# Edge-count build: larger ScalarE share of the duplicate-key comparisons, and a new release condition for the key-row ring

A Trainium2 kernel in raw Bass, reviewed for correctness before it was run.

## The reference

~~~python
import numpy as np
import jax
import jax.numpy as jnp
def _softmax(x, axis=-1):
    return jax.nn.softmax(x, axis=axis)
def _gelu(x):
    return jax.nn.gelu(x, approximate=True)
def _silu(x):
    return jax.nn.silu(x)
def _sigmoid(x):
    return jax.nn.sigmoid(x)
def _layernorm(x, axis=-1, eps=1e-05):
    m = jnp.mean(x, axis=axis, keepdims=True)
    v = jnp.var(x, axis=axis, keepdims=True)
    return (x - m) / jnp.sqrt(v + eps)
def _scatter_add(tgt, idx, src, axis=0):
    return tgt.at[idx].add(src)
def _segment_sum(src, seg, n):
    return jax.ops.segment_sum(src, seg, n)
kernel_name = 'mk_gnn_resnorm_d4_gnn_r32_03b42f'
def setup_inputs(seed: int=0):
    np.random.seed(seed)
    _w = jnp.asarray
    def _rec_inputs():
        import jax
        import jax.numpy as jnp
        _gk = jax.random.key(seed)
        x = -0.0003713 + 1 * jax.random.normal(jax.random.fold_in(_gk, 1), (3125, 128), jnp.float32)
        _s = jax.random.randint(jax.random.fold_in(_gk, 2), (50000,), 0, 3125, jnp.int32)
        _d = jax.random.randint(jax.random.fold_in(_gk, 3), (50000,), 0, 3125, jnp.int32)
        _loop = jnp.arange(3125, dtype=jnp.int32)
        src = jnp.concatenate([_s, _d, _loop])
        dst = jnp.concatenate([_d, _s, _loop])
        _o = jnp.argsort(dst, stable=True)
        src = src[_o]
        dst = dst[_o]
        return (x, src, dst)
    x, src, dst = _rec_inputs()
    def _L0_gnn_setup():
        import jax, jax.numpy as jnp
        import numpy as np
        N_NODES = 3125
        key = jax.random.key(seed)
        k1, k2, k3, k4, k5 = jax.random.split(key, 5)
        in_dim, out_dim = (128, 128)
        x = jax.random.normal(k1, (N_NODES, in_dim), dtype=jnp.float32)
        edge_index = jax.random.randint(k2, (2, 18750), 0, N_NODES, dtype=jnp.int64)
        s = 1.0 / np.sqrt(in_dim)
        W_rel = jax.random.uniform(k3, (out_dim, in_dim), jnp.float32, -s, s)
        W_root = jax.random.uniform(k4, (out_dim, in_dim), jnp.float32, -s, s)
        b_rel = jax.random.uniform(k5, (out_dim,), jnp.float32, -s, s)
        return {'x': x, 'edge_index': edge_index, 'W_rel': W_rel, 'W_root': W_root, 'b_rel': b_rel}
    _L0_gnn_all = _L0_gnn_setup()
    _L0_gnn_in = {k: v for k, v in _L0_gnn_all.items() if k in ('W_rel', 'W_root', 'b_rel')}
    del _L0_gnn_all
    def _L1_gnn_setup():
        import jax, jax.numpy as jnp
        import numpy as np
        N_NODES = 3125
        N_EDGES = 50000
        D_IN = 128
        D_OUT = 128
        key = jax.random.key(seed)
        k1, k2, k3 = jax.random.split(key, 3)
        x = jax.random.normal(k1, (N_NODES, D_IN), dtype=jnp.float32)
        edge_index = jax.random.randint(k2, (2, N_EDGES), 0, N_NODES, dtype=jnp.int32)
        W = jax.random.normal(k3, (D_IN, D_OUT), dtype=jnp.float32) / np.sqrt(D_IN)
        b = jnp.zeros((D_OUT,), dtype=jnp.float32)
        return {'x': x, 'edge_index': edge_index, 'W': W, 'b': b}
    _L1_gnn_all = _L1_gnn_setup()
    _L1_gnn_in = {k: v for k, v in _L1_gnn_all.items() if k in ('W', 'b')}
    del _L1_gnn_all
    def _L2_gnn_setup():
        import jax, jax.numpy as jnp
        import numpy as np
        N_NODES = 50000
        D = 128
        N_EDGES = 25000
        def _gcn_layer(h, W, b, row, col, mask, n_nodes):
            h = h @ W.T + b
            deg = jax.ops.segment_sum(mask.astype(h.dtype), row, num_segments=n_nodes)
            deg_inv_sqrt = jnp.where(deg > 0, jax.lax.rsqrt(jnp.maximum(deg, 1.0)), 0.0)
            norm = deg_inv_sqrt[row] * deg_inv_sqrt[col] * mask.astype(h.dtype)
            msg = norm[:, None] * h[row]
            return jax.ops.segment_sum(msg, col, num_segments=n_nodes)
        key = jax.random.key(seed)
        ks = jax.random.split(key, 9)
        x = jax.random.normal(ks[0], (N_NODES, D), dtype=jnp.float32)
        edge_index = jax.random.randint(ks[1], (2, N_EDGES), 0, N_NODES, dtype=jnp.int64)
        lim = 1.0 / np.sqrt(D)
        params = {}
        for i in range(3):
            params[f'W{i}'] = jax.random.uniform(ks[2 + 2 * i], (D, D), jnp.float32, -lim, lim)
            params[f'b{i}'] = jax.random.uniform(ks[3 + 2 * i], (D,), jnp.float32, -lim, lim)
        return {'x': x, 'edge_index': edge_index, **params}
    _L2_gnn_all = _L2_gnn_setup()
    _L2_gnn_in = {k: v for k, v in _L2_gnn_all.items() if k in ('W0', 'b0', 'W1', 'b1', 'W2', 'b2')}
    del _L2_gnn_all
    def _L3_gnn_setup():
        import jax, jax.numpy as jnp
        import numpy as np
        import math
        N_NODES = 50000
        N_EDGES = 20000
        IN_FEATS = 128
        HEADS = 8
        OUT_FEATS = 16
        D_FF = 4 * IN_FEATS
        def layer_norm(x, g, b, eps=1e-05):
            mu = jnp.mean(x, axis=-1, keepdims=True)
            var = jnp.mean(jnp.square(x - mu), axis=-1, keepdims=True)
            return (x - mu) * jax.lax.rsqrt(var + eps) * g + b
        key = jax.random.key(seed)
        ks = jax.random.split(key, 10)
        s = 0.05
        return {'feat': jax.random.normal(ks[0], (N_NODES, IN_FEATS), jnp.float32), 'src': jax.random.randint(ks[1], (N_EDGES,), 0, N_NODES, jnp.int32), 'dst': jax.random.randint(ks[2], (N_EDGES,), 0, N_NODES, jnp.int32), 'Wq': jax.random.normal(ks[3], (IN_FEATS, HEADS * OUT_FEATS), jnp.float32) * s, 'Wk': jax.random.normal(ks[4], (IN_FEATS, HEADS * OUT_FEATS), jnp.float32) * s, 'Wv': jax.random.normal(ks[5], (IN_FEATS, HEADS * OUT_FEATS), jnp.float32) * s, 'ln1_g': jnp.ones((IN_FEATS,), jnp.float32), 'ln1_b': jnp.zeros((IN_FEATS,), jnp.float32), 'W1': jax.random.normal(ks[6], (IN_FEATS, D_FF), jnp.float32) * s, 'b1': jnp.zeros((D_FF,), jnp.float32), 'prelu_a': jnp.full((D_FF,), 0.25, jnp.float32), 'W2': jax.random.normal(ks[7], (D_FF, IN_FEATS), jnp.float32) * s, 'b2': jnp.zeros((IN_FEATS,), jnp.float32)}
    _L3_gnn_all = _L3_gnn_setup()
    _L3_gnn_in = {k: v for k, v in _L3_gnn_all.items() if k in ('Wq', 'Wk', 'Wv', 'ln1_g', 'ln1_b', 'W1', 'b1', 'prelu_a', 'W2', 'b2')}
    del _L3_gnn_all
    return {'x': x, 'src': src, 'dst': dst, 'L0_gnn_W_rel': _L0_gnn_in['W_rel'], 'L0_gnn_W_root': _L0_gnn_in['W_root'], 'L0_gnn_b_rel': _L0_gnn_in['b_rel'], 'L1_gnn_W': _L1_gnn_in['W'], 'L1_gnn_b': _L1_gnn_in['b'], 'L2_gnn_W0': _L2_gnn_in['W0'], 'L2_gnn_b0': _L2_gnn_in['b0'], 'L2_gnn_W1': _L2_gnn_in['W1'], 'L2_gnn_b1': _L2_gnn_in['b1'], 'L2_gnn_W2': _L2_gnn_in['W2'], 'L2_gnn_b2': _L2_gnn_in['b2'], 'L3_gnn_Wq': _L3_gnn_in['Wq'], 'L3_gnn_Wk': _L3_gnn_in['Wk'], 'L3_gnn_Wv': _L3_gnn_in['Wv'], 'L3_gnn_ln1_g': _L3_gnn_in['ln1_g'], 'L3_gnn_ln1_b': _L3_gnn_in['ln1_b'], 'L3_gnn_W1': _L3_gnn_in['W1'], 'L3_gnn_b1': _L3_gnn_in['b1'], 'L3_gnn_prelu_a': _L3_gnn_in['prelu_a'], 'L3_gnn_W2': _L3_gnn_in['W2'], 'L3_gnn_b2': _L3_gnn_in['b2']}
def reference(x, src, dst, L0_gnn_W_rel, L0_gnn_W_root, L0_gnn_b_rel, L1_gnn_W, L1_gnn_b, L2_gnn_W0, L2_gnn_b0, L2_gnn_W1, L2_gnn_b1, L2_gnn_W2, L2_gnn_b2, L3_gnn_Wq, L3_gnn_Wk, L3_gnn_Wv, L3_gnn_ln1_g, L3_gnn_ln1_b, L3_gnn_W1, L3_gnn_b1, L3_gnn_prelu_a, L3_gnn_W2, L3_gnn_b2):
    import jax
    import jax.numpy as jnp
    def _L0_gnn_ref(x, edge_index, W_rel, W_root, b_rel):
        import jax, jax.numpy as jnp
        import numpy as np
        N_NODES = 3125
        src, dst = (edge_index[0], edge_index[1])
        agg = jax.ops.segment_sum(x[src], dst, num_segments=N_NODES)
        out = agg @ W_rel.T + b_rel + x @ W_root.T
        return out
    def _L1_gnn_ref(x, edge_index, W, b):
        import jax, jax.numpy as jnp
        import numpy as np
        N_NODES = 3125
        N_EDGES = 50000
        D_IN = 128
        D_OUT = 128
        N = x.shape[0]
        src, dst = (edge_index[0], edge_index[1])
        loop = jnp.arange(N, dtype=src.dtype)
        src = jnp.concatenate([src, loop])
        dst = jnp.concatenate([dst, loop])
        deg = jax.ops.segment_sum(jnp.ones(dst.shape, dtype=x.dtype), dst, num_segments=N)
        deg_inv_sqrt = jax.lax.rsqrt(deg)
        norm = deg_inv_sqrt[src] * deg_inv_sqrt[dst]
        h = x @ W
        msg = h[src] * norm[:, None]
        out = jax.ops.segment_sum(msg, dst, num_segments=N)
        return jax.nn.relu(out + b)
    def _L2_gnn_ref(x, edge_index, W0, b0, W1, b1, W2, b2):
        import jax, jax.numpy as jnp
        import numpy as np
        N_NODES = 50000
        D = 128
        N_EDGES = 25000
        def _gcn_layer(h, W, b, row, col, mask, n_nodes):
            h = h @ W.T + b
            deg = jax.ops.segment_sum(mask.astype(h.dtype), row, num_segments=n_nodes)
            deg_inv_sqrt = jnp.where(deg > 0, jax.lax.rsqrt(jnp.maximum(deg, 1.0)), 0.0)
            norm = deg_inv_sqrt[row] * deg_inv_sqrt[col] * mask.astype(h.dtype)
            msg = norm[:, None] * h[row]
            return jax.ops.segment_sum(msg, col, num_segments=n_nodes)
        row, col = (edge_index[0], edge_index[1])
        mask = row != col
        h = x
        for W, b in ((W0, b0), (W1, b1), (W2, b2)):
            h_new = jax.nn.relu(_gcn_layer(h, W, b, row, col, mask, x.shape[0]))
            h = h + h_new
        return h
    def _L3_gnn_ref(feat, src, dst, Wq, Wk, Wv, ln1_g, ln1_b, W1, b1, prelu_a, W2, b2):
        import jax, jax.numpy as jnp
        import numpy as np
        import math
        N_NODES = 50000
        N_EDGES = 20000
        IN_FEATS = 128
        HEADS = 8
        OUT_FEATS = 16
        D_FF = 4 * IN_FEATS
        def layer_norm(x, g, b, eps=1e-05):
            mu = jnp.mean(x, axis=-1, keepdims=True)
            var = jnp.mean(jnp.square(x - mu), axis=-1, keepdims=True)
            return (x - mu) * jax.lax.rsqrt(var + eps) * g + b
        N = feat.shape[0]
        feat_c = jax.lax.stop_gradient(feat)
        q = (feat @ Wq).reshape(N, HEADS, OUT_FEATS)
        k = (feat_c @ Wk).reshape(N, HEADS, OUT_FEATS)
        v = (feat_c @ Wv).reshape(N, HEADS, OUT_FEATS)
        e = jnp.einsum('ehd,ehd->eh', k[src], q[dst]) / math.sqrt(OUT_FEATS * HEADS)
        m = jax.ops.segment_max(e, dst, num_segments=N)
        e_exp = jnp.exp(e - m[dst])
        denom = jax.ops.segment_sum(e_exp, dst, num_segments=N)
        a = e_exp / denom[dst]
        msg = v[src] * a[:, :, None]
        ft2 = jax.ops.segment_sum(msg, dst, num_segments=N)
        rst = ft2.reshape(feat.shape) + feat
        rst = layer_norm(rst, ln1_g, ln1_b)
        h = rst @ W1 + b1
        h = jnp.where(h >= 0, h, prelu_a * h)
        ffn = h @ W2 + b2
        rst = layer_norm(rst + ffn, ln1_g, ln1_b)
        return rst
    edge_index = jnp.stack([src, dst])
    x = _layernorm(x + _L0_gnn_ref(x, edge_index, L0_gnn_W_rel, L0_gnn_W_root, L0_gnn_b_rel), axis=-1)
    x = _layernorm(x + _L1_gnn_ref(x, edge_index, L1_gnn_W, L1_gnn_b), axis=-1)
    x = _layernorm(x + _L2_gnn_ref(x, edge_index, L2_gnn_W0, L2_gnn_b0, L2_gnn_W1, L2_gnn_b1, L2_gnn_W2, L2_gnn_b2), axis=-1)
    x = _layernorm(x + _L3_gnn_ref(x, src, dst, L3_gnn_Wq, L3_gnn_Wk, L3_gnn_Wv, L3_gnn_ln1_g, L3_gnn_ln1_b, L3_gnn_W1, L3_gnn_b1, L3_gnn_prelu_a, L3_gnn_W2, L3_gnn_b2), axis=-1)
    return x
_drawn_inputs = setup_inputs
def setup_inputs(seed=0):
    import zlib
    import numpy as np
    out = dict(_drawn_inputs(seed))
    spreads = {'L1_gnn_b': (0.0, 0.1),
     'L3_gnn_ln1_g': (1.0, 0.2),
     'L3_gnn_ln1_b': (0.0, 0.1),
     'L3_gnn_b1': (0.0, 0.1),
     'L3_gnn_prelu_a': (0.25, 0.6),
     'L3_gnn_b2': (0.0, 0.1)}
    factors = {'L0_gnn_b_rel': 2.787,
     'L2_gnn_b0': 3.089,
     'L2_gnn_b1': 2.734,
     'L2_gnn_b2': 3.235,
     'L3_gnn_Wq': 8.0,
     'L3_gnn_Wk': 8.0}
    for name, (base, spread) in spreads.items():
        noise = np.random.default_rng([zlib.crc32(name.encode()), seed]).standard_normal(out[name].shape)
        drawn = base * np.exp(spread * noise) if base else spread * noise
        out[name] = jnp.asarray(drawn.astype(out[name].dtype))
    for name, factor in factors.items():
        out[name] = (out[name] * factor).astype(out[name].dtype)
    return out
~~~

## The kernel before

This version passed the check below.

Parts that the change does not touch are left out, as marked.

~~~python
from contextlib import ExitStack
import concourse.bass as bass
import numpy as np
from concourse import mybir
ALU = mybir.AluOpType
ACT = mybir.ActivationFunctionType
AX_X = mybir.AxisListType.X
F32 = mybir.dt.float32
BF16 = mybir.dt.bfloat16
I32 = mybir.dt.int32
U32 = mybir.dt.uint32
N = 3125
D = 128
TP = 125
TILES = N // TP
UN = 5
TURNS = TILES // UN
E = 103125
CC = 15
GROUP = TP * CC
GROUPS = E // GROUP
PAIRS = CC * (CC - 1) // 2
SLOTS = 5
HEADS = 8
HD = D // HEADS
TERMS_Q = (1, 1, 2, 2, 1, 3)
TERMS_K = (1, 2, 1, 2, 3, 1)
KR = len(TERMS_Q) * HD
KM = KR + 3
VW = HD + 1
DFF = 4 * D
LATER = 2048.0
DUMP = N * N
BIG = 1.0e30
FMAX = 3.0e38
EPS = 1.0e-5
SCORE_SCALE = float(1.0 / np.sqrt(HD * HEADS))
MMW = 512
ONE_PART = 256.0
assert GROUP * GROUPS == E and GROUPS % SLOTS == 0 and GROUP < LATER
class Steps:
    def __init__(self, engine, semaphore):
        self.engine, self.semaphore = engine, semaphore
        self.count, self.turn, self.per = 0, None, 0
    def loop(self, turn, per):
        self.turn, self.per, self.first = turn, per, self.count
    def end(self, turns):
        assert self.count - self.first == self.per
        self.count = self.first + turns * self.per
        self.turn = None
    def done(self, instruction):
        instruction.then_inc(self.semaphore, 1)
        self.count += 1
        self.engine.wait_ge(self.semaphore, self.count if self.turn is None else self.turn * self.per + self.count)
def program(nc, x, x_t, src, dst, src_columns, dst_columns, ident, own_weight, dump_index, w_rel_t, w_root_t,
            b_rel, w_gcn, b_gcn, w_prop_t, b_prop, wq, wk, wv, ln_g, ln_b, w1, b1, prelu_a, w2, b2, out):
    counts = nc.dram_tensor("edge_counts", (N * N + GROUP, 1), F32).ap()
    counts_rows = counts[0:N * N].rearrange("(s d) o -> s (d o)", d=N)
    keys_dram = nc.dram_tensor("edge_keys", (E,), F32).ap()
    scale_dram = nc.dram_tensor("node_scale", (N,), F32).ap()
    parts_dram = nc.dram_tensor("head_parts", (2, 3, D, N), BF16).ap()
    with ExitStack() as whole:
        def keep(name, shape, dt):
            return whole.enter_context(nc.sbuf_tensor(name, shape, dt))
        node = keep("node", [TP, TILES * D], F32)
        eye = keep("eye", [128, 128], F32)
        ones = keep("ones", [128, 128], F32)
        zeros = keep("zeros", [128, MMW], BF16)
        scattered = whole.enter_context(nc.semaphore("scattered"))
        build_counts(nc, scattered, src, dst, src_columns, dst_columns, ident, x, own_weight, dump_index, counts,
                     counts_rows, keys_dram, node, eye, ones)
        with ExitStack() as graph:
            def hold(name, shape, dt):
                return graph.enter_context(nc.sbuf_tensor(name, shape, dt))
            feat = hold("feat", [D, N], F32)
            in_degree = hold("in_degree", [TP, TILES], F32)
            out_degree = hold("out_degree", [TP, TILES], F32)
            loops = hold("loops", [TP, TILES], F32)
            gcn_scale = hold("gcn_scale", [TP, TILES], F32)
            prop_scale = hold("prop_scale", [TP, TILES], F32)
            prop_scale_row = hold("prop_scale_row", [D, N], F32)
            more = hold("more", [1, 1], I32)
            stats = hold("stats", [TP, TILES, 6], F32)
            rstd = hold("rstd", [TP, 4, TILES], F32)
            w_a = hold("w_a", [D, D], F32)
            w_b = hold("w_b", [D, D], F32)
            w_c = hold("w_c", [D, D], F32)
            w_p = hold("w_p", [D, 3, D], F32)
            b_a = hold("b_a", [1, D], F32)
            b_p = hold("b_p", [1, 3, D], F32)
            b_c = hold("b_c", [TP, D], F32)
            not_eye = hold("not_eye", [TP, TP], F32)
            load_graph_weights(nc, x_t, w_rel_t, w_root_t, b_rel, w_gcn, b_gcn, w_prop_t, b_prop,
                               feat, w_a, w_b, w_c, w_p, b_a, b_p, b_c, zeros, not_eye, eye)
            sums = hold("sums", [D, N], F32)
            aggregated = graph.enter_context(nc.psum_tensor("aggregated", [128, 4096], F32))
            aggregate(nc, "l0", counts_rows, node, aggregated, zeros, eye,
                      degrees=(in_degree, out_degree, loops, ones[0:TP, 0:1]))
            combine_l0(nc, aggregated, sums, feat, node, w_a, w_b, b_a, ones, stats)
            normalise(nc, "n0", node, stats, rstd)
            degree_scales(nc, aggregated, eye, more, in_degree, out_degree, loops, gcn_scale, prop_scale,
                          scale_dram, prop_scale_row)
            aggregate_parts(nc, "l1", counts_rows, node, aggregated, zeros, more, gcn_scale, eye, ALU.add)
            combine_l1(nc, aggregated, sums, node, w_c, b_c, gcn_scale, stats)
            normalise(nc, "n1", node, stats, rstd)
            def places(u, rows, columns):
                return psum_slot(aggregated, u, rows, columns)
            to_features(nc, "tf", node, feat, eye, places)
            for layer in range(3):
                aggregate_parts(nc, f"p{layer}", counts_rows, None, aggregated, zeros, more, prop_scale, not_eye,
                                ALU.mult, project=(feat, w_p[:, layer, :], b_p[:, layer, :], ones))
                add_propagated(nc, f"r{layer}", aggregated, prop_scale_row, feat)
            to_nodes_and_add(nc, feat, node, eye, stats, places)
            normalise(nc, "n2", node, stats, rstd)
        mixed = keep("mixed", [TP, TILES * D], F32)
        with ExitStack() as attention:
            def hold(name, shape, dt):
                return attention.enter_context(nc.sbuf_tensor(name, shape, dt))
            queries = hold("queries", [KM, HEADS, N], BF16)
            keys = hold("keys", [KM, HEADS, N], BF16)
            values = hold("values", [TP, TILES, HEADS, VW], F32)
            project_heads(nc, node, eye, wq, wk, wv, parts_dram, queries, keys, values)
            with ExitStack() as most:
                maxima = most.enter_context(nc.sbuf_tensor("maxima", [TP, TILES, HEADS], F32))
                score_maxima(nc, counts_rows, queries, keys, maxima, eye)
                put_maxima(nc, maxima, queries, eye)
            attend(nc, counts_rows, queries, keys, values, node, mixed, zeros, eye)
        feed_forward(nc, node, mixed, eye, ones, ln_g, ln_b, w1, b1, prelu_a, w2, b2, out)
def sems(ctx, nc, *names):
    taken = [ctx.enter_context(nc.semaphore(n)) for n in names]
    def zero():
        with nc.Block() as block:
            @block.sync
            def _(sp):
                for s in taken:
                    sp.sem_clear(s)
    ctx.callback(zero)
    return taken
def wait_apart(engine, semaphore, value, passed):
    engine.wait_ge(semaphore, value)
    engine.sem_inc(passed, 1)
def tile(a, t, w):
    return a[:, bass.ds(t * w, w)]
def build_counts(nc, scattered, src, dst, src_columns, dst_columns, ident, x, own_weight, dump_index, counts,
                 counts_rows, keys_dram, node, eye, ones):
    ACT_C, ACT_FROM = 6, CC - 4
    MATCH_PLACE = (0, 1, 2, 0, 1)
    with ExitStack() as ctx:
        def sb(name, shape, dt):
            return ctx.enter_context(nc.sbuf_tensor(name, shape, dt))
        flat = E // TP
        zero = sb("zero", [TP, N], F32)
        src_flat = sb("src_flat", [TP, flat], I32)
        dst_flat = sb("dst_flat", [TP, flat], I32)
        key_flat = sb("key_flat", [TP, flat], F32)
        src_sb = sb("src_sb", [TP, GROUPS * CC], I32)
        dst_sb = sb("dst_sb", [TP, GROUPS * CC], I32)
        key = sb("key", [TP, GROUPS * CC], F32)
        offset = sb("offset", [TP, GROUPS, CC], F32)
        weight = sb("weight", [TP, TP], F32)
        dump = sb("dump", [TP, CC], F32)
        key_row = sb("key_row", [TP, SLOTS, GROUP], F32)
        own_match = sb("own_match", [TP, CC, TP], BF16)
        minus_key = sb("minus_key", [TP, GROUPS * CC], F32)
        match = sb("match", [TP, 3, PAIRS, TP], BF16)
        distance = sb("distance", [TP, 2, (CC - ACT_FROM) * TP], F32)
        act_later = sb("act_later", [TP, SLOTS, ACT_C], F32)
        own = sb("own", [TP, SLOTS, CC], F32)
        later = sb("later", [TP, SLOTS, CC], F32)
        total = sb("total", [TP, CC], F32)
        kept = sb("kept", [TP, CC], F32)
        amount = sb("amount", [TP, SLOTS, CC], F32)
        word = sb("word", [TP, SLOTS, CC], U32)
        unit = sb("unit", [TP, 1], BF16)
        psum = ctx.enter_context(nc.psum_tensor("earlier", [128, SLOTS, 512], F32))
        (zero_set, edges_in, consts_in, zeroed, key_set, key_ready, keys_out, index_step, words_free, passed,
         compared, summed, distance_set, act_compared) = sems(
            ctx, nc, "zero_set", "edges_in", "consts_in", "zeroed", "key_set", "key_ready", "keys_out", "index_step",
            "words_free", "counts_passed", "compared", "summed", "distance_set", "act_compared")
        row_in = sems(ctx, nc, *[f"row_in{s}" for s in range(SLOTS)])
        per = 2 * CC - 1
        def pairs(s, c, start, end):
            at = first_pair[c] - c - 1
            return match[:, MATCH_PLACE[s], at + start:at + end, :].rearrange("p k e -> p (k e)")
        first_pair = [c * (2 * CC - 1 - c) // 2 for c in range(CC)]
        block = ctx.enter_context(nc.Block())
        @block.sync
        def _(sp):
            sp.dma_start(src_flat[:, :], src.rearrange("(p n) -> p n", p=TP)).then_inc(edges_in, 16)
            sp.dma_start(dst_flat[:, :], dst.rearrange("(p n) -> p n", p=TP)).then_inc(edges_in, 16)
            sp.dma_start(src_sb[:, :], src_columns).then_inc(edges_in, 16)
            sp.dma_start(dst_sb[:, :], dst_columns).then_inc(edges_in, 16)
            sp.dma_start(weight[:, :], own_weight).then_inc(consts_in, 16)
            sp.dma_start(dump[:, :], dump_index).then_inc(consts_in, 16)
            sp.wait_ge(key_set, 1)
            sp.dma_start(keys_dram.rearrange("(p n) -> p n", p=TP), key_flat[:, :]).then_inc(keys_out, 16)
            sp.wait_ge(keys_out, 16)
            def load_rows(b, s):
                sp.dma_start(key_row[:, s, :], keys_dram[bass.ds(b * GROUP, GROUP)].unsqueeze(0)
                             .broadcast_to([TP, GROUP])).then_inc(row_in[s], 16)
            for s in range(SLOTS):
                load_rows(s, s)
            with sp.Fori(1, GROUPS // SLOTS) as t:
                for s in range(SLOTS):
                    sp.wait_ge(compared, t * (SLOTS * per) + (s + 1 - SLOTS) * per)
                    sp.wait_ge(act_compared, t * (SLOTS * ACT_C) + ((s + 1 - SLOTS) * ACT_C + 2))
                    load_rows(t * SLOTS + s, s)
        @block.scalar
        def _(act):
            act.dma_start(node[:, :].rearrange("p (t d) -> p t d", d=D),
                          x.rearrange("(t p) d -> p t d", p=TP)).then_inc(consts_in, 16)
            act.dma_start(eye[:, :], ident).then_inc(consts_in, 16)
            act.wait_ge(zero_set, 1)
            with act.Fori(0, TILES) as t:
                act.dma_start(counts_rows[bass.ds(t * TP, TP), :], zero[:, :]).then_inc(zeroed, 16)
            act.dma_start(counts[N * N:N * N + GROUP].rearrange("(p c) o -> p (c o)", p=TP),
                          zero[:, 0:CC]).then_inc(zeroed, 16)
            act.wait_ge(consts_in, 64)
            act.wait_ge(key_ready, 5)
            act.sem_inc(act_compared, 2)
            with act.Fori(0, GROUPS // SLOTS) as t:
                for s in range(SLOTS):
                    b = t * SLOTS + s
                    act.wait_ge(row_in[s], t * 16 + 16)
                    act.wait_ge(summed, b + 1)
                    for c in range(ACT_C):
                        n = b * ACT_C + c
                        act.wait_ge(act_compared, n + 1)
                        act.activation(distance[:, c % 2, :], key_row[:, s, ACT_FROM * TP:GROUP], ACT.Abs,
                                       bias=minus_key[:, bass.ds(b * CC + c, 1)]).then_inc(distance_set, 1)
                        act.wait_ge(distance_set, n + 1)
                        act.activation(pairs(s, c, ACT_FROM, CC), distance[:, c % 2, :], ACT.Relu,
                                       bias=ones[0:TP, 0:1], scale=-1.0,
                                       accum_out=act_later[:, s, c:c + 1]).then_inc(act_compared, 1)
        @block.vector
        def _(dve):
            dve.memset(zero[:, :], 0.0).then_inc(zero_set, 1)
            dve.memset(ones[:, :], 1.0).then_inc(key_ready, 1)
            dve.memset(later[:, :, :], 0.0).then_inc(key_ready, 1)
            dve.memset(unit[:, :], 1.0).then_inc(key_ready, 1)
            dve.wait_ge(edges_in, 64)
            dve.scalar_tensor_tensor(out=key_flat[:, :], in0=src_flat[:, :], scalar=float(N), in1=dst_flat[:, :],
                                     op0=ALU.mult, op1=ALU.add).then_inc(key_set, 1)
            dve.scalar_tensor_tensor(out=key[:, :], in0=src_sb[:, :], scalar=float(N), in1=dst_sb[:, :],
                                     op0=ALU.mult, op1=ALU.add).then_inc(key_ready, 1)
            dve.wait_ge(consts_in, 64)
            dve.wait_ge(key_ready, 4)
            dve.tensor_scalar(minus_key[:, :], key[:, :], -1.0, None, ALU.mult).then_inc(key_ready, 1)
            dve.tensor_tensor(offset[:, :, :], key[:, :].rearrange("p (g c) -> p g c", c=CC),
                              dump[:, :].unsqueeze(1).broadcast_to([TP, GROUPS, CC]),
                              ALU.subtract).then_inc(key_ready, 1)
            dve.wait_ge(key_ready, 6)
            step = Steps(dve, index_step)
            def compare(b, s, turn, first=False):
                if not first:
                    dve.wait_ge(compared, b * per)
                dve.wait_ge(row_in[s], turn * 16 + 16)
                dve.wait_ge(summed, b + 1)
                for c in range(CC):
                    one = key[:, bass.ds(b * CC + c, 1)]
                    dve.scalar_tensor_tensor(
                        out=own_match[:, c, :], in0=key_row[:, s, c * TP:(c + 1) * TP], scalar=one,
                        in1=weight[:, :], op0=ALU.is_equal, op1=ALU.mult,
                        accum_out=own[:, s, c:c + 1]).then_inc(compared, 1)
                    if c < CC - 1:
                        end = ACT_FROM if c < ACT_C else CC
                        dve.tensor_scalar(pairs(s, c, c + 1, end), key_row[:, s, (c + 1) * TP:end * TP], one, 0.0, ALU.is_equal, ALU.add,
                                          accum_out=later[:, s, c:c + 1]).then_inc(compared, 1)
            def address(b, s):
                dve.wait_ge(compared, b * per + per)
                dve.wait_ge(words_free, b + 1)
                dve.wait_ge(act_compared, b * ACT_C + (ACT_C + 2))
                step.done(dve.tensor_tensor(later[:, s, 0:ACT_C], later[:, s, 0:ACT_C], act_later[:, s, :], ALU.add))
                step.done(dve.scalar_tensor_tensor(out=total[:, :], in0=later[:, s, :], scalar=LATER, in1=own[:, s, :],
                                                   op0=ALU.mult, op1=ALU.add))
                step.done(dve.scalar_tensor_tensor(out=kept[:, :], in0=total[:, :], scalar=LATER,
                                                   in1=offset[:, bass.ds(b, 1), :].rearrange("p o c -> p (o c)"),
                                                   op0=ALU.is_lt, op1=ALU.mult))
                dve.tensor_copy(amount[:, s, 0:1], own[:, s, 0:1])
                step.done(dve.tensor_tensor(word[:, s, :], kept[:, :], dump[:, :], ALU.add))
                dve.wait_ge(summed, b + 3)
                step.done(dve.tensor_tensor(amount[:, s, 1:CC], psum[0:TP, s, 1:CC], own[:, s, 1:CC], ALU.add))
            compare(0, 0, 0, first=True)
            with dve.Fori(0, GROUPS // SLOTS - 1) as t:
                step.loop(t, SLOTS * 5)
                for s in range(SLOTS):
                    compare(t * SLOTS + (s + 1), (s + 1) % SLOTS, t + (s + 1) // SLOTS)
                    address(t * SLOTS + s, s)
                step.end(GROUPS // SLOTS - 1)
            for b in range(GROUPS - SLOTS, GROUPS):
                if b + 1 < GROUPS:
                    compare(b + 1, (b + 1) % SLOTS, (b + 1) // SLOTS)
                address(b, b % SLOTS)
        @block.tensor
        def _(pe):
            pe.wait_ge(key_ready, 3)
            pe.sem_inc(summed, 2)
            with pe.Fori(0, GROUPS // SLOTS) as t:
                for s in range(SLOTS):
                    pe.wait_ge(compared, t * (SLOTS * per) + (s + 1) * per)
                    pe.wait_ge(act_compared, t * (SLOTS * ACT_C) + ((s + 1) * ACT_C + 2))
                    for later_c in range(1, CC):
                        for c in range(later_c):
                            ins = matmul(pe, psum[0:TP, s, later_c:later_c + 1],
                                         pairs(s, c, later_c, later_c + 1), unit[:, :],
                                         c == 0, c == later_c - 1)
                    ins.then_inc(summed, 1)
        @block.gpsimd
        def _(pool):
            pool.sem_inc(words_free, SLOTS)
            pool.wait_ge(zeroed, 16 * (TILES + 1))
            with pool.Fori(0, GROUPS // SLOTS) as t:
                for s in range(SLOTS):
                    wait_apart(pool, index_step, t * (SLOTS * 5) + (s * 5 + 5), passed)
                    for c in range(CC):
                        pool.indirect_dma_start(
                            counts, bass.IndirectOffsetOnAxis(ap=word[:, s, c:c + 1], axis=0),
                            amount[:, s, c:c + 1], None, compute_op=ALU.add).then_inc(scattered, 16)
                    wait_apart(pool, scattered, t * (SLOTS * CC * 16) + (s + 1) * CC * 16, passed)
                    pool.sem_inc(words_free, 1)
def load_graph_weights(nc, x_t, w_rel_t, w_root_t, b_rel, w_gcn, b_gcn, w_prop_t, b_prop,
                       feat, w_a, w_b, w_c, w_p, b_a, b_p, b_c, zeros, not_eye, eye):
    with ExitStack() as ctx:
        weights_in, = sems(ctx, nc, "weights_in")
        consts_set, = sems(ctx, nc, "consts_set")
        block = ctx.enter_context(nc.Block())
        @block.sync
        def _(sp):
            loads = [(feat[:, :], x_t), (w_a[:, :], w_rel_t), (w_b[:, :], w_root_t), (w_c[:, :], w_gcn),
                     (b_a[:, :], b_rel.unsqueeze(0)), (b_c[:, :], b_gcn.unsqueeze(0).broadcast_to([TP, D]))]
            for layer in range(3):
                loads += [(w_p[:, layer, :], w_prop_t[layer]), (b_p[:, layer, :], b_prop[layer].unsqueeze(0))]
            for to, of in loads:
                sp.dma_start(to, of).then_inc(weights_in, 16)
            sp.wait_ge(weights_in, 16 * len(loads))
        @block.vector
        def _(dve):
            dve.memset(zeros[:, :], 0.0).then_inc(consts_set, 1)
            dve.tensor_scalar(not_eye[:, :], eye[0:TP, 0:TP], -1.0, 1.0, ALU.mult, ALU.add)
def matmul(pe, out, lhs_t, rhs, start, stop):
    return pe.matmul(out, lhs_t, rhs, start=start, stop=stop, skip_group_check=True)
def aggregate(nc, tag, counts_rows, node, aggregated, zeros, eye, degrees=None, scale=None,
              diagonal=None, diagonal_op=None, project=None):
    with ExitStack() as ctx:
        def sb(name, shape, dt):
            return ctx.enter_context(nc.sbuf_tensor(f"{tag}_{name}", shape, dt))
        ring = sb("ring", [TP, UN, N], F32)
        rows = sb("rows", [TP, UN, D], F32)
        column = sb("column", [D, UN, TP], F32)
        scratch = sb("scratch", [TP, UN, TP], F32)
        if degrees:
            column_sums = sb("column_sums", [TP, N], F32)
            spent = sb("spent", [TP, UN, N], BF16)
        ring_in = sems(ctx, nc, *[f"{tag}_ring_in{u}" for u in range(UN)])
        (tile_used, rows_set, ready, columns_set, projected, row_summed, whole_set, degree_done) = sems(
            ctx, nc, *[f"{tag}_{n}" for n in ("tile_used", "rows_set", "ready", "columns_set", "projected",
                                              "row_summed", "whole_set", "degree_done")])
        spare = aggregated[:, 3584:4096]
        degree_sum = spare[0:TP, 0:TILES]
        block = ctx.enter_context(nc.Block())
        @block.sync
        def _(sp):
            def load(j, u):
                sp.dma_start(ring[:, u, :], counts_rows[bass.ds(j * TP, TP), :]).then_inc(ring_in[u], 16)
            with sp.Fori(0, TURNS) as t:
                for u in range(UN):
                    sp.wait_ge(tile_used, t * UN + (u + 1))
                    if degrees:
                        sp.wait_ge(row_summed, t * UN + (u + 1))
                    load(t * UN + u, u)
        @block.vector
        def _(dve):
            if degrees:
                in_degree, out_degree, loops, _ = degrees
                dve.sem_inc(ready, UN)
                dve.memset(column_sums[:, :], 0.0).then_inc(whole_set, 1)
                with dve.Fori(0, TURNS) as t:
                    for u in range(UN):
                        j = t * UN + u
                        dve.wait_ge(ring_in[u], t * 16 + 16)
                        dve.wait_ge(ready, j + 1)
                        dve.wait_ge(whole_set, j + 1)
                        dve.tensor_tensor(column_sums[:, :], column_sums[:, :], ring[:, u, :],
                                          ALU.add).then_inc(whole_set, 1)
                        dve.scalar_tensor_tensor(
                            out=scratch[:, u, :], in0=ring[:, u, bass.ds(j * TP, TP)], scalar=1.0,
                            in1=eye[0:TP, 0:TP], op0=ALU.mult, op1=ALU.mult,
                            accum_out=loops[:, bass.ds(j, 1)]).then_inc(ready, 1)
                dve.wait_ge(degree_done, 1)
                dve.tensor_copy(in_degree[:, :], degree_sum)
            else:
                dve.sem_inc(ready, UN)
                with dve.Fori(0, TURNS) as t:
                    for u in range(UN):
                        j = t * UN + u
                        dve.wait_ge(ring_in[u], t * 16 + 16)
                        block_of = ring[:, u, bass.ds(j * TP, TP)]
                        dve.tensor_tensor(block_of, block_of, diagonal[0:TP, 0:TP],
                                          diagonal_op).then_inc(ready, 1)
        @block.scalar
        def _(act):
# ... lines 402 to 461 left out
def aggregate_parts(nc, tag, counts_rows, node, aggregated, zeros, more, scale, diagonal, diagonal_op, project=None):
    with ExitStack() as ctx:
        def sb(name, shape, dt):
            return ctx.enter_context(nc.sbuf_tensor(f"{tag}_{name}", shape, dt))
# ... lines 466 to 611 left out
SUM_GROUPS = [(g, min(4, TILES - g)) for g in range(0, TILES, 4)]
# ... lines 613 to 618 left out
def combine_l0(nc, aggregated, sums, feat, node, w_rel, w_root, b_rel, ones, stats):
    with ExitStack() as ctx:
        staged = ctx.enter_context(nc.sbuf_tensor("c0_staged", [D, UN, TP], F32))
        column = ctx.enter_context(nc.sbuf_tensor("c0_column", [D, UN, TP], F32))
# ... lines 623 to 664 left out
def combine_l1(nc, aggregated, sums, node, w, b, scale, stats):
    with ExitStack() as ctx:
        staged = ctx.enter_context(nc.sbuf_tensor("c1_staged", [D, UN, TP], F32))
        biased = ctx.enter_context(nc.sbuf_tensor("c1_biased", [TP, UN, D], F32))
# ... lines 669 to 708 left out
def normalise(nc, tag, node, stats, rstd):
    with ExitStack() as ctx:
# ... lines 711 to 714 left out
        SPLIT = 14
# ... lines 716 to 745 left out
def degree_scales(nc, aggregated, eye, more, in_degree, out_degree, loops, gcn_scale, prop_scale, scale_dram, prop_scale_row):
    with ExitStack() as ctx:
        def sb(name):
            return ctx.enter_context(nc.sbuf_tensor(name, [TP, TILES], F32))
# ... lines 750 to 752 left out
        top = ctx.enter_context(nc.sbuf_tensor("ds_top", [TP, 1], F32))
        highest = ctx.enter_context(nc.sbuf_tensor("ds_highest", [1, 1], F32))
        above = ctx.enter_context(nc.sbuf_tensor("ds_above", [1, 1], F32))
# ... lines 756 to 793 left out
def to_features(nc, tag, node, feat, eye, places):
    with ExitStack() as ctx:
        staged = ctx.enter_context(nc.sbuf_tensor(f"{tag}_staged", [TP, UN, D], F32))
# ... lines 797 to 819 left out
def add_propagated(nc, tag, aggregated, prop_scale_row, feat):
    with ExitStack() as ctx:
        gained = ctx.enter_context(nc.sbuf_tensor(f"{tag}_gained", [D, TURNS, UN * TP], F32))
# ... lines 823 to 835 left out
def to_nodes_and_add(nc, feat, node, eye, stats, places):
    with ExitStack() as ctx:
        staged = ctx.enter_context(nc.sbuf_tensor("tn_staged", [D, UN, TP], F32))
# ... lines 839 to 867 left out
def project_heads(nc, node, eye, wq, wk, wv, parts_dram, queries, keys, values):
    with ExitStack() as ctx:
        def sb(name, shape, dt):
            return ctx.enter_context(nc.sbuf_tensor(name, shape, dt))
        W = N // TURNS
        BUFS = 4
# ... lines 874 to 878 left out
        psum = ctx.enter_context(nc.psum_tensor("ph_psum", [128, 4096], F32))
# ... lines 880 to 982 left out
def score_maxima(nc, counts_rows, queries, keys, maxima, eye):
    PIECES, BUFFERS = 4, 3
    W = -(-N // PIECES)
    MASKS = -(-TILES // 4)
    with ExitStack() as ctx:
        def sb(name, shape, dt):
            return ctx.enter_context(nc.sbuf_tensor(name, shape, dt))
# ... lines 990 to 994 left out
        psum = ctx.enter_context(nc.psum_tensor("sm_psum", [128, 4096], F32))
        column_in = sems(ctx, nc, "sm_column_in0", "sm_column_in1")
        turned, mask_set, scored, piece_done, big_set, reduced, passed = sems(
            ctx, nc, "sm_turned", "sm_mask_set", "sm_scored", "sm_piece_done", "sm_big_set",
            "sm_reduced", "sm_passed")
        per = HEADS * PIECES
        def buffer(n):
            at = n % BUFFERS * 1024
# ... lines 1003 to 1017 left out
        def _(pe):
# ... lines 1019 to 1029 left out
            def scores(i, next_slot=None):
                for h in range(HEADS):
                    for c in range(PIECES):
                        n = h * PIECES + c
                        back = 2 if n < 2 else BUFFERS
                        pe.wait_ge(piece_done, i * per + (n + 1 - back + BUFFERS))
                        w = min(W, N - c * W)
                        at = buffer(n)
# ... lines 1038 to 1051 left out
        def _(act):
            act.wait_ge(big_set, 1)
            def mask(i, s, first=False):
                if not first:
                    act.wait_ge(piece_done, (i - 1) * per + BUFFERS)
                for g in range(MASKS):
                    w = (min(4 * g + 4, TILES) - 4 * g) * TP
# ... lines 1059 to 1066 left out
        def _(dve):
# ... lines 1068 to 1070 left out
            def largest(i, s):
                dve.wait_ge(reduced, i + 1)
                dve.wait_ge(mask_set, (i + 1) * MASKS)
                for n in range(per):
                    c = n % PIECES
                    w = min(W, N - c * W)
                    dve.wait_ge(piece_done, i * per + (n - 1 + BUFFERS))
                    wait_apart(dve, scored, i * per + (n + 1), passed)
                    dve.tensor_tensor_reduce(lowered[:, n % 2, 0:w], buffer(n)[:, 0:w], barred[:, s, c * W:c * W + w],
                                             1.0, -FMAX, ALU.subtract, ALU.max,
                                             partial[:, s, n:n + 1]).then_inc(piece_done, 1)
                dve.wait_ge(piece_done, i * per + (per + BUFFERS))
                dve.tensor_reduce(maxima[:, bass.ds(i, 1), :].rearrange("p o h -> p (o h)"),
                                  partial[:, s, :].rearrange("p (h c) -> p h c", c=PIECES), AX_X, ALU.max
# ... lines 1085 to 1089 left out
def put_maxima(nc, maxima, queries, eye):
    with ExitStack() as ctx:
        def sb(name, shape, dt):
            return ctx.enter_context(nc.sbuf_tensor(name, shape, dt))
# ... lines 1094 to 1098 left out
        psum = ctx.enter_context(nc.psum_tensor("pm_psum", [128, 8, 1024], BF16))
# ... lines 1100 to 1143 left out
def attend(nc, counts_rows, queries, keys, values, node, mixed, zeros, eye):
    with ExitStack() as ctx:
        def sb(name, shape, dt):
            return ctx.enter_context(nc.sbuf_tensor(name, shape, dt))
# ... lines 1148 to 1155 left out
        psum = ctx.enter_context(nc.psum_tensor("at_psum", [128, 4096], F32))
        column_in = sems(ctx, nc, "at_column_in0", "at_column_in1")
        query_set, scored, exp_set, weighted, summed, taken_set, turned, shared, step_sem = sems(
            ctx, nc, "at_query_set", "at_scored", "at_exp_set", "at_weighted", "at_summed", "at_taken_set",
            "at_turned", "at_shared", "at_step")
        PLACE = [j % 3 for j in range(TILES - 2)] + [0, 2]
        BACK = [next(k for k in range(1, 4) if k == 3 or PLACE[j - k] == PLACE[j]) for j in range(TILES)]
        AHEAD = 3
        CG = 128 // 4
# ... lines 1165 to 1195 left out
        def _(pe):
# ... lines 1197 to 1202 left out
            def sum_up(i, j, s):
                pe.wait_ge(weighted, i * TILES + (j + 1 + UN))
                for h in range(HEADS):
                    row, at = h % 4 * CG, h // 4 * 128
                    ins = matmul(pe, sums_at(s)[row:row + VW, at:at + TP], values[:, j, h, :],
                                 weights[:, j % UN, h, :], False, True)
                ins.then_inc(summed, 1)
            def turn(i, s):
                pe.wait_ge(taken_set, i + 1)
# ... lines 1212 to 1245 left out
        def _(dve):
            dve.sem_inc(weighted, UN)
            dve.sem_inc(summed, UN)
            dve.sem_inc(shared, 2)
            step = Steps(dve, step_sem)
            def weigh(i, j, s, u):
                dve.wait_ge(exp_set, i * TILES + j + 4)
                dve.wait_ge(summed, i * TILES + j + 1)
                edges = column[:, s, bass.ds(j, 1), :].broadcast_to([TP, HEADS, TP])
                dve.scalar_tensor_tensor(out=weights[:, u, :, :], in0=exps[:, u, :, :], scalar=FMAX, in1=edges,
                                         op0=ALU.min, op1=ALU.mult).then_inc(weighted, 1)
            def take(i, s):
                dve.wait_ge(summed, i * TILES + (TILES + UN))
                dve.tensor_copy(taken[:, :, :], sums_at(s).rearrange("p (k n) -> p k n", k=2)[:, :, 0:TP]
                                ).then_inc(taken_set, 1)
# ... lines 1261 to 1290 left out
def feed_forward(nc, node, mixed, eye, ones, ln_g, ln_b, w1, b1, prelu_a, w2, b2, out):
    with ExitStack() as ctx:
        def sb(name, shape, dt):
            return ctx.enter_context(nc.sbuf_tensor(name, shape, dt))
        CH = DFF // 128
# ... lines 1296 to 1310 left out
        psum = ctx.enter_context(nc.psum_tensor("ff_psum", [128, 4096], F32))
# ... lines 1312 to 1317 left out
        PLACE = (0, 1, 2, 0, 1)
# ... lines 1319 to 1344 left out
        with ExitStack() as inner:
# ... lines 1346 to 1350 left out
            AHEAD = UN - 2
# ... lines 1352 to 1465 left out
_NAMES = ["x", "x_t", "src", "dst", "src_columns", "dst_columns", "ident", "own_weight", "dump_index", "w_rel_t", "w_root_t",
# ... lines 1467 to 1474 left out
def kernel(**inputs):
# ... lines 1476 to 1492 left out
    for name in _NAMES:
        arrays[name] = np.ascontiguousarray(arrays[name])
        a = arrays[name]
        args[name] = nc.dram_tensor(f"in_{name}", a.shape, mybir.dt.from_np(a.dtype), kind="ExternalInput").ap()
    out = nc.dram_tensor("out_nodes", (N, D), F32, kind="ExternalOutput").ap()
# ... lines 1498 to 1501 left out
~~~

## The change

The count-matrix build compares each group of 1875 edge keys with itself, split between VectorE and ScalarE, and TensorE sums the match blocks. This version gives ScalarE a larger rectangle of that triangle: the first eight key columns against the last five blocks, instead of six against four. The sync engine now releases a key-row slot on TensorE's `summed` count alone. TensorE already waits for both comparing engines, so one wait replaces two.

~~~diff
--- before.py
+++ after.py
@@ -142,9 +142,9 @@
 def tile(a, t, w):
     return a[:, bass.ds(t * w, w)]
 def build_counts(nc, scattered, src, dst, src_columns, dst_columns, ident, x, own_weight, dump_index, counts,
                  counts_rows, keys_dram, node, eye, ones):
-    ACT_C, ACT_FROM = 6, CC - 4
+    ACT_C, ACT_FROM = 8, CC - 5
     MATCH_PLACE = (0, 1, 2, 0, 1)
     with ExitStack() as ctx:
         def sb(name, shape, dt):
             return ctx.enter_context(nc.sbuf_tensor(name, shape, dt))
@@ -201,10 +201,9 @@
             for s in range(SLOTS):
                 load_rows(s, s)
             with sp.Fori(1, GROUPS // SLOTS) as t:
                 for s in range(SLOTS):
-                    sp.wait_ge(compared, t * (SLOTS * per) + (s + 1 - SLOTS) * per)
-                    sp.wait_ge(act_compared, t * (SLOTS * ACT_C) + ((s + 1 - SLOTS) * ACT_C + 2))
+                    sp.wait_ge(summed, t * SLOTS + (s + 1 - SLOTS + 2))
                     load_rows(t * SLOTS + s, s)
         @block.scalar
         def _(act):
             act.dma_start(node[:, :].rearrange("p (t d) -> p t d", d=D),
~~~

## The check

The check is the build for the chip, then a run in the instruction-level simulator with its race detector on. The run must end, and the outputs must be finite and agree with the reference within bounds. The ways it can end:

A. it passes
B. a data race: two accesses to the same memory (SBUF, PSUM or DRAM) that nothing orders, a PSUM bank conflict among them
C. a semaphore race: a wait that different increments can meet, or an increment or clear that is not ordered with a wait and can change what the wait sees
D. deadlock or hang: instructions wait on each other for ever, whether the build finds the cycle, the simulator stops, or the run times out
E. NaN or inf turns up in an output or on the way
F. wrong values: finite, but they differ from the reference by more than the check allows
G. a read of memory that was never written or still holds another tile's data, or an access out of bounds
H. the build refuses the kernel: no space, an operand or instruction that the hardware rules do not allow, or a check of the builder such as low-precision accumulation
I. the chip stops the program with an error

## The review, before the run

**Key-row ring (the place that deserves the least trust).** SP writes `key_row[:, s, :]`. VectorE's `compare` and ScalarE's `Abs` read it. The two direct waits are gone, leaving `sp.wait_ge(summed, t * SLOTS + (s + 1 - SLOTS + 2))`.
- Let b' = 5t + s - 5 be the slot's former group. The wait is for b' + 3.
- `summed` is seeded by `pe.sem_inc(summed, 2)` and rises by one per group, on the last matmul. Only TensorE increments it. The value b' + 3 therefore means that group b' is summed.
- Before those matmuls, TensorE waits for `compared` at (b'+1)·29, which is all 29 VectorE reads of that group.
- It also waits for `act_compared` at (b'+1)·8 + 2, which is all eight Relus. Each Relu waits on `distance_set` for its Abs, so every Abs read has finished.
- Both readers are ordered before the DMA, through TensorE. Ordering of this kind was already needed: reuse of `act_later` runs VectorE, TensorE, ScalarE by way of `summed`.

**Wait values and progress.** At t=1, s=0 the value is 3, so group 0 is summed. At t=10, s=4 it is 52, so group 49 is summed, and the final count is 57. Loading group b needs only the sum of b-5, which depends on rows already loaded, so no cycle forms. At most one DMA per `row_in[s]` is in flight, and its earlier waits have passed.

**Partition of the triangle.** For c < 8, VectorE writes blocks c+1..9 and ScalarE writes blocks 10..14. At c=7 VectorE still has blocks 8 and 9, so no slice is empty. For c ≥ 8, VectorE writes c+1..14.
- For c=7, `first_pair` is 77 and `at` is 69. VectorE fills pairs 77–78 and ScalarE fills 79–83.
- The two writers are disjoint and every pair TensorE reads is written.

**Shapes.** `distance` is 2×625 wide. The key-row slice 1250:1875 and the `pairs` output are both 625 wide. `act_later` is [125, 5, 8] and is added to `later[:, s, 0:ACT_C]`, also eight wide. Every wait on `act_compared` uses `ACT_C`; no literal 6 or 4 of the old split remains in the function.

**Distance double buffer.** n = 8b + c and `ACT_C` is even, so c % 2 equals n % 2. Waiting for `act_compared` at n+1, with a seed of 2, means Relu n-2 has finished. That Relu was the last reader of the same half.

**Match buffers.** `MATCH_PLACE` (0,1,2,0,1) reuses a place after two groups at the soonest. Both writers wait for `summed` at b+1, which means b-2 is summed. This is unchanged and sufficient.

**`act_later` reuse.** ScalarE at group b knows b-2 is summed, so `compare(b-2)` is done. `address(b-5)` precedes it on VectorE, and its read is closed by `step.done`. Safe.

**PSUM.** There is one 2 KiB bank per slot. TensorE's wait for `compared` of group b puts VectorE's read of group b-5 before reuse.

**Space.** The largest tiles are `match` at 78,750 B, `key_row` at 37,500 B, `node` at 12,800 B and `zero` at 12,500 B. The total is about 181 kB per partition, and the change adds 1,040 B. The Trainium skill's SBUF page gives about 208 KiB usable.

**Numerics.** Keys are below 3125² = 9,765,625, under 2^24, so differences are exact in fp32. Relu(1-|d|) is then exactly 1 or 0, and the counts are exact. Moving pairs between engines does not change the result.

**Teardown.** The semaphore clears run in a separate block after this one closes. SP's new wait on `summed` lies inside the block.

Chances: A 0.94, B 0.02, C 0.01, D 0.01, E 0.002, F 0.006, G 0.003, H 0.008, I 0.001.
Forecast: A

## The result

The version passed the check.

## An earlier try

An earlier version of this change failed with a data race:

~~~text
RaceCondition: Single-core race (core 0)
WRITE(distance) without proper synchronization with prior op READ(distance) which is Activation instruction #46, but this WRITE is only synchronized with Activation instructions through #45.
Prior Instruction I-264 : ACT Activation wait:S[distance_set]>=R[Activation_tmp_253] out=[dt.bfloat16@match_set+10625:[[39375, 125], [1, 625]], dt.float32@act_later_set+8:[[45, 125], [1, 1]]] in=[dt.float32@distance_set:[[1250, 125], [1, 625]], dt.float32@ones_set:[[128, 125], [1, 1]], -1, 0] func=ActivationFunctionType.Relu  update:S[act_compared]++1
Current Instruction I-280 : ACT Activation out=[dt.float32@distance_set:[[1250, 125], [1, 625]]] in=[dt.float32@key_row_set+3125:[[9375, 125], [1, 625]], dt.float32@minus_key_set:R[Activation_tmp_278][[825, 125], [1, 1]], 1, 0] func=ActivationFunctionType.Abs  update:S[distance_set]++1
~~~

From that version to this one:

~~~diff
--- before.py
+++ after.py
@@ -137,19 +137,19 @@
     ctx.callback(zero)
     return taken
 def wait_apart(engine, semaphore, value, passed):
     engine.wait_ge(semaphore, value)
     engine.sem_inc(passed, 1)
 def tile(a, t, w):
     return a[:, bass.ds(t * w, w)]
 def build_counts(nc, scattered, src, dst, src_columns, dst_columns, ident, x, own_weight, dump_index, counts,
                  counts_rows, keys_dram, node, eye, ones):
-    ACT_C, ACT_FROM = 9, CC - 5
+    ACT_C, ACT_FROM = 8, CC - 5
     MATCH_PLACE = (0, 1, 2, 0, 1)
     with ExitStack() as ctx:
         def sb(name, shape, dt):
             return ctx.enter_context(nc.sbuf_tensor(name, shape, dt))
         flat = E // TP
         zero = sb("zero", [TP, N], F32)
         src_flat = sb("src_flat", [TP, flat], I32)
         dst_flat = sb("dst_flat", [TP, flat], I32)
         key_flat = sb("key_flat", [TP, flat], F32)
~~~

## Which parts matter

Each of these was run through the same check:

- the change without its part at lines 146 to 146 (from `ACT_C, ACT_FROM = 6, CC - 4`) of the kernel before: passed the check
- the change without its part at lines 205 to 206 (from `sp.wait_ge(compared, t * (SLOTS * per) + (s + 1 - SLOTS) * per)`) of the kernel before: passed the check

## Why

**The distance double buffer decides whether the new split is legal.** ScalarE writes `distance[:, c % 2, :]` with Abs, and Relu reads it back. Before each Abs stands `act.wait_ge(act_compared, n + 1)`, with `n = b * ACT_C + c` and a seed of 2 from `act.sem_inc(act_compared, 2)`. The wait therefore promises that Relus up to n-2 have finished, and nothing about Relu n-1.

That suffices only if Abs n last shared its half with Relu n-2 or an earlier one. The half is chosen by `c % 2`, which restarts at 0 in every group. With `ACT_C` at 8, a group ends at c=7 on half 1 and the next begins at c=0 on half 0. The halves keep alternating across the edge, so c % 2 equals n % 2 throughout.

The earlier try had `ACT_C, ACT_FROM = 9, CC - 5`. There group 0 ends at c=8, n=8, on half 0, and group 1 begins at c=0, n=9, again on half 0. Its wait is for 10, which the seed and eight Relus meet, so Relu n=8 may still be reading.

The tool text names this edge. The prior Relu writes `act_later_set+8`, which is slot 0, c=8. The current Abs reads `key_row_set+3125`, which is 1875 + 1250 and so slot 1, and writes `distance_set` at offset 0. The report says the write is synchronised only through #45 while the read is #46, one instruction short. Turning 9 into 8 is the whole difference to the version that passed.

**The key-row ring is safe through TensorE.** SP now waits on `sp.wait_ge(summed, t * SLOTS + (s + 1 - SLOTS + 2))`. For the slot's former group b' = 5t + s - 5, that is b' + 3. After the seed of 2, it means group b' is summed. TensorE summed it only after its waits for 29 `compared` counts and 8 `act_compared` counts per group. These cover every VectorE read and every Relu, and each Relu waits on `distance_set` for its Abs.

A constant one lower would promise only group b'-1 and let the DMA overwrite rows still being compared (not run).

**Every match block has exactly one writer.** For c < 8 VectorE stops at `end = ACT_FROM if c < ACT_C else CC`, and ScalarE fills `pairs(s, c, ACT_FROM, CC)`. At c=7 VectorE still writes blocks 8 and 9. Raising `ACT_C` to 11 would make c=10 start at 11 and end at 10, a slice that makes no sense (not run).

**Values.** Keys stay below 3125², under 2^24, so `Relu(1 - |d|)` on integer differences gives 1 or 0, as `is_equal` does. Moving pairs between engines leaves the counts alone.

**The two parts are independent.** The old split of 6 and 4 with the new wait passed, and the split of 8 and 5 with the old two waits passed. Neither part repairs the other.

**Not settled.** No run shows 9 with a half chosen by n % 2, which would also alternate correctly. Nor does any run shown say whether either part saves time.

## On a chip

The pass shows ordering and values in the simulator only; no chip run is shown. The Trainium skill's ScalarE page says activation functions are evaluated from tables generated to a per-function error budget, 1 ULP for relu and abs, so exact 0 and 1 matches on silicon rest on how exact those two are for integer inputs, which nothing shown measures.

## The review in hindsight

The forecast was right. The step that closed the real danger was "`ACT_C` is even, so c % 2 equals n % 2", followed by reading the wait of n+1 with a seed of 2 as "Relu n-2 has finished". The failed try with 9 confirms that this parity was the condition on which the buffer rested.

The ranking was off. The review called the key-row ring "the place that deserves the least trust", yet that part passes with either split, and its chain through TensorE closed by counting. The `distance` buffer depends on a constant the change edits, with no assert to guard it. The code showed this: the half is picked by `c`, the wait is counted in `n`, and the two agree across a group edge only for even `ACT_C`. The review proved it safe without saying that one odd value breaks it.

The line on space checks out: all the tiles held during the build, the four named ones (141,550 B) among them, sum to about 181 kB, and the growth of 1,040 B is 1,000 for `distance` and 40 for `act_later`.

## What to carry to other kernels

When a change alters the trip count of an inner loop, check every buffer whose slot is picked by the inner index modulo its depth while its wait counts over all trips. The two agree across the outer edge only if the trip count is a multiple of the depth; here 8 passed and 9 raced. When a direct wait on several readers is replaced by one wait on a later engine, confirm that the later engine waited, itself or through others, for every one of those readers, and count the seed.
